# Token-mix inputs: the `time_maa` bias add moves from VectorE to an in-place ScalarE pass over four PSUM banks, and VectorE multiplies a whole bank by `xx`

A Trainium2 kernel in raw Bass, reviewed for correctness before it was run.

## The reference

~~~python
import numpy as np
import jax
import jax.numpy as jnp
def _softmax(x, axis=-1):
    return jax.nn.softmax(x, axis=axis)
def _gelu(x):
    return jax.nn.gelu(x, approximate=True)
def _silu(x):
    return jax.nn.silu(x)
def _sigmoid(x):
    return jax.nn.sigmoid(x)
def _layernorm(x, axis=-1, eps=1e-05):
    m = jnp.mean(x, axis=axis, keepdims=True)
    v = jnp.var(x, axis=axis, keepdims=True)
    return (x - m) / jnp.sqrt(v + eps)
def _scatter_add(tgt, idx, src, axis=0):
    return tgt.at[idx].add(src)
def _segment_sum(src, seg, n):
    return jax.ops.segment_sum(src, seg, n)
kernel_name = 'mk_seq_preln_d1_jaxref_r2_7beefe'
def setup_inputs(seed: int=0):
    np.random.seed(seed)
    _w = jnp.asarray
    def _L0_attn_setup():
        import jax, jax.numpy as jnp
        import numpy as np
        B, T, NE, H = (4, 512, 512, 16)
        HS = NE // H
        EPS = 0.00064
        def _forward(x, time_maa_x, time_maa, maa_w1, maa_w2, decay_w1, decay_w2, aaa_w1, aaa_w2, kkk_w1, kkk_w2, gate_w1, gate_w2, ma_w1, ma_w2, mk_w1, mk_w2, time_decay, time_faaaa, time_aaaaa, time_misc_a, time_misc_k, Wr, Wk, Wv, Wo, ln_w, ln_b):
            Bx, Tx, C = x.shape
            xx = jnp.pad(x, ((0, 0), (1, 0), (0, 0)))[:, :Tx] - x
            mix = x + xx * time_maa_x
            lo = jnp.tanh(jnp.einsum('btc,dc->btd', mix, maa_w1)).reshape(Bx, Tx, 4, 32)
            lo = jnp.einsum('btgk,gkc->gbtc', lo, maa_w2)
            xm = x[None] + xx[None] * (lo + time_maa)
            xrg, xwa, xk, xv = (xm[0], xm[1], xm[2], xm[3])
            r = xrg @ Wr.T
            g = jnp.tanh(xrg @ gate_w1.T) @ gate_w2
            k = xk @ Wk.T
            v = xv @ Wv.T
            w2 = jnp.tanh(xwa @ decay_w1.T) @ decay_w2
            w = -jax.nn.softplus(-(time_decay + w2)) - 0.5
            kk = k + jnp.tanh(xk @ kkk_w1.T) @ kkk_w2
            kkh = kk.reshape(Bx, Tx, H, HS)
            kk = (kkh / jnp.maximum(jnp.linalg.norm(kkh, axis=-1, keepdims=True), 1e-12)).reshape(Bx, Tx, C)
            a = jax.nn.sigmoid(time_aaaaa + xwa @ aaa_w1.T @ aaa_w2)
            ma = jax.nn.sigmoid(time_misc_a + xwa @ ma_w1.T @ ma_w2)
            k = k * ma + k * a * (1.0 - ma)
            mk = jax.nn.sigmoid(time_misc_k + xk @ mk_w1.T @ mk_w2)
            k = k * jnp.exp(w * mk)
            b = -kk * a
            def to_th(t):
                return t.reshape(Bx, Tx, H, HS).transpose(1, 0, 2, 3)
            qt, wt, kt, vt, at, bt = map(to_th, (r, w, k, v, kk, b))
            wt = jnp.exp(-jnp.exp(wt))
            def step(s, inp):
                q_, w_, k_, v_, a_, b_ = inp
                sa = jnp.einsum('bhij,bhj->bhi', s, a_)
                s = s * w_[:, :, None, :] + sa[..., None] * b_[:, :, None, :] + v_[..., None] * k_[:, :, None, :]
                return (s, jnp.einsum('bhij,bhj->bhi', s, q_))
            s0 = jnp.zeros((Bx, H, HS, HS), x.dtype)
            _, y = jax.lax.scan(step, s0, (qt, wt, kt, vt, at, bt))
            y = y.transpose(1, 0, 2, 3).reshape(Bx, Tx, C)
            yg = y.reshape(Bx, Tx, H, HS)
            mu = yg.mean(-1, keepdims=True)
            var = ((yg - mu) ** 2).mean(-1, keepdims=True)
            y = ((yg - mu) / jnp.sqrt(var + EPS)).reshape(Bx, Tx, C) * ln_w + ln_b
            rk = (r.reshape(Bx, Tx, H, HS) * k.reshape(Bx, Tx, H, HS) * time_faaaa.reshape(H, HS)).sum(-1, keepdims=True)
            y = y + (rk * v.reshape(Bx, Tx, H, HS)).reshape(Bx, Tx, C)
            return y * g @ Wo.T
        key = jax.random.key(seed)
        ks = jax.random.split(key, 30)
        def rn(k, shape, s):
            return jax.random.normal(k, shape, jnp.float32) * s
        d = {}
        d['x'] = jax.random.normal(ks[0], (B, T, NE), jnp.float32)
        d['time_maa_x'] = jax.random.uniform(ks[1], (NE,), jnp.float32)
        d['time_maa'] = jax.random.uniform(ks[2], (4, 1, 1, NE), jnp.float32)
        d['maa_w1'] = rn(ks[3], (128, NE), 0.02)
        d['maa_w2'] = rn(ks[4], (4, 32, NE), 0.02)
        d['decay_w1'] = rn(ks[5], (64, NE), 0.02)
        d['decay_w2'] = rn(ks[6], (64, NE), 0.02)
        d['aaa_w1'] = rn(ks[7], (16, NE), 0.02)
        d['aaa_w2'] = rn(ks[8], (16, NE), 0.02)
        d['kkk_w1'] = rn(ks[9], (16, NE), 0.02)
        d['kkk_w2'] = rn(ks[10], (16, NE), 0.02)
        d['gate_w1'] = rn(ks[11], (128, NE), 0.02)
        d['gate_w2'] = rn(ks[12], (128, NE), 0.02)
        d['ma_w1'] = rn(ks[13], (16, NE), 0.02)
        d['ma_w2'] = rn(ks[14], (16, NE), 0.02)
        d['mk_w1'] = rn(ks[15], (16, NE), 0.02)
        d['mk_w2'] = rn(ks[16], (16, NE), 0.02)
        d['time_decay'] = jnp.linspace(-6.5, -1.5, NE, dtype=jnp.float32)
        d['time_faaaa'] = rn(ks[17], (NE,), 0.02)
        d['time_aaaaa'] = rn(ks[18], (NE,), 0.02)
        d['time_misc_a'] = rn(ks[19], (NE,), 0.02)
        d['time_misc_k'] = rn(ks[20], (NE,), 0.02)
        d['Wr'] = rn(ks[21], (NE, NE), 0.5 / NE ** 0.5)
        d['Wk'] = rn(ks[22], (NE, NE), 0.05 / NE ** 0.5)
        d['Wv'] = rn(ks[23], (NE, NE), 0.5 / NE ** 0.5)
        d['Wo'] = rn(ks[24], (NE, NE), 1.0 / NE ** 0.5)
        d['ln_w'] = jnp.ones((NE,), jnp.float32)
        d['ln_b'] = jnp.zeros((NE,), jnp.float32)
        return d
    _L0_attn_in = _L0_attn_setup()
    def _L0_ffn_setup():
        import jax, jax.numpy as jnp
        import numpy as np
        B, S, IN, OUT = (4, 4096, 512, 512)
        EPS = 1e-06
        def _xla_quantized_matmul(x2d, weight_q, weight_scale):
            amax = jnp.max(jnp.abs(x2d), axis=-1, keepdims=True)
            x_scale = jnp.maximum(amax, EPS) / 127.0
            x_q = jnp.clip(jnp.round(x2d / x_scale), -128, 127).astype(jnp.int8)
            acc = jax.lax.dot_general(x_q, weight_q, (((1,), (1,)), ((), ())), preferred_element_type=jnp.int32)
            return acc.astype(jnp.float32) * x_scale * weight_scale[None, :]
        key = jax.random.key(seed)
        k1, k2, k3, k4 = jax.random.split(key, 4)
        x = jax.random.normal(k1, (B, S, IN), dtype=jnp.float32)
        weight_q = jax.random.randint(k2, (OUT, IN), -128, 128, dtype=jnp.int32).astype(jnp.int8)
        weight_scale = jax.random.uniform(k3, (OUT,), dtype=jnp.float32, minval=0.001, maxval=0.01)
        bias = jax.random.normal(k4, (OUT,), dtype=jnp.float32) * 0.01
        return {'x': x, 'weight_q': weight_q, 'weight_scale': weight_scale, 'bias': bias}
    _L0_ffn_in = _L0_ffn_setup()
    _d = {'L0_attn_x': _L0_attn_in['x'], 'L0_attn_time_maa_x': _L0_attn_in['time_maa_x'], 'L0_attn_time_maa': _L0_attn_in['time_maa'], 'L0_attn_maa_w1': _L0_attn_in['maa_w1'], 'L0_attn_maa_w2': _L0_attn_in['maa_w2'], 'L0_attn_decay_w1': _L0_attn_in['decay_w1'], 'L0_attn_decay_w2': _L0_attn_in['decay_w2'], 'L0_attn_aaa_w1': _L0_attn_in['aaa_w1'], 'L0_attn_aaa_w2': _L0_attn_in['aaa_w2'], 'L0_attn_kkk_w1': _L0_attn_in['kkk_w1'], 'L0_attn_kkk_w2': _L0_attn_in['kkk_w2'], 'L0_attn_gate_w1': _L0_attn_in['gate_w1'], 'L0_attn_gate_w2': _L0_attn_in['gate_w2'], 'L0_attn_ma_w1': _L0_attn_in['ma_w1'], 'L0_attn_ma_w2': _L0_attn_in['ma_w2'], 'L0_attn_mk_w1': _L0_attn_in['mk_w1'], 'L0_attn_mk_w2': _L0_attn_in['mk_w2'], 'L0_attn_time_decay': _L0_attn_in['time_decay'], 'L0_attn_time_faaaa': _L0_attn_in['time_faaaa'], 'L0_attn_time_aaaaa': _L0_attn_in['time_aaaaa'], 'L0_attn_time_misc_a': _L0_attn_in['time_misc_a'], 'L0_attn_time_misc_k': _L0_attn_in['time_misc_k'], 'L0_attn_Wr': _L0_attn_in['Wr'], 'L0_attn_Wk': _L0_attn_in['Wk'], 'L0_attn_Wv': _L0_attn_in['Wv'], 'L0_attn_Wo': _L0_attn_in['Wo'], 'L0_attn_ln_w': _L0_attn_in['ln_w'], 'L0_attn_ln_b': _L0_attn_in['ln_b'], 'L0_ffn_weight_q': _L0_ffn_in['weight_q'], 'L0_ffn_weight_scale': _L0_ffn_in['weight_scale'], 'L0_ffn_bias': _L0_ffn_in['bias']}
    _x0 = _d['L0_attn_x']
    _d['L0_attn_x'] = jax.random.normal(jax.random.fold_in(jax.random.key(seed), 1), (2, 4096, 512), dtype=_x0.dtype)
    del _x0
    return _d
def reference(L0_attn_x, L0_attn_time_maa_x, L0_attn_time_maa, L0_attn_maa_w1, L0_attn_maa_w2, L0_attn_decay_w1, L0_attn_decay_w2, L0_attn_aaa_w1, L0_attn_aaa_w2, L0_attn_kkk_w1, L0_attn_kkk_w2, L0_attn_gate_w1, L0_attn_gate_w2, L0_attn_ma_w1, L0_attn_ma_w2, L0_attn_mk_w1, L0_attn_mk_w2, L0_attn_time_decay, L0_attn_time_faaaa, L0_attn_time_aaaaa, L0_attn_time_misc_a, L0_attn_time_misc_k, L0_attn_Wr, L0_attn_Wk, L0_attn_Wv, L0_attn_Wo, L0_attn_ln_w, L0_attn_ln_b, L0_ffn_weight_q, L0_ffn_weight_scale, L0_ffn_bias):
    def _L0_attn_ref(x, time_maa_x, time_maa, maa_w1, maa_w2, decay_w1, decay_w2, aaa_w1, aaa_w2, kkk_w1, kkk_w2, gate_w1, gate_w2, ma_w1, ma_w2, mk_w1, mk_w2, time_decay, time_faaaa, time_aaaaa, time_misc_a, time_misc_k, Wr, Wk, Wv, Wo, ln_w, ln_b):
        import jax, jax.numpy as jnp
        import numpy as np
        B, T, NE, H = (4, 512, 512, 16)
        HS = NE // H
        EPS = 0.00064
        def _forward(x, time_maa_x, time_maa, maa_w1, maa_w2, decay_w1, decay_w2, aaa_w1, aaa_w2, kkk_w1, kkk_w2, gate_w1, gate_w2, ma_w1, ma_w2, mk_w1, mk_w2, time_decay, time_faaaa, time_aaaaa, time_misc_a, time_misc_k, Wr, Wk, Wv, Wo, ln_w, ln_b):
            Bx, Tx, C = x.shape
            xx = jnp.pad(x, ((0, 0), (1, 0), (0, 0)))[:, :Tx] - x
            mix = x + xx * time_maa_x
            lo = jnp.tanh(jnp.einsum('btc,dc->btd', mix, maa_w1)).reshape(Bx, Tx, 4, 32)
            lo = jnp.einsum('btgk,gkc->gbtc', lo, maa_w2)
            xm = x[None] + xx[None] * (lo + time_maa)
            xrg, xwa, xk, xv = (xm[0], xm[1], xm[2], xm[3])
            r = xrg @ Wr.T
            g = jnp.tanh(xrg @ gate_w1.T) @ gate_w2
            k = xk @ Wk.T
            v = xv @ Wv.T
            w2 = jnp.tanh(xwa @ decay_w1.T) @ decay_w2
            w = -jax.nn.softplus(-(time_decay + w2)) - 0.5
            kk = k + jnp.tanh(xk @ kkk_w1.T) @ kkk_w2
            kkh = kk.reshape(Bx, Tx, H, HS)
            kk = (kkh / jnp.maximum(jnp.linalg.norm(kkh, axis=-1, keepdims=True), 1e-12)).reshape(Bx, Tx, C)
            a = jax.nn.sigmoid(time_aaaaa + xwa @ aaa_w1.T @ aaa_w2)
            ma = jax.nn.sigmoid(time_misc_a + xwa @ ma_w1.T @ ma_w2)
            k = k * ma + k * a * (1.0 - ma)
            mk = jax.nn.sigmoid(time_misc_k + xk @ mk_w1.T @ mk_w2)
            k = k * jnp.exp(w * mk)
            b = -kk * a
            def to_th(t):
                return t.reshape(Bx, Tx, H, HS).transpose(1, 0, 2, 3)
            qt, wt, kt, vt, at, bt = map(to_th, (r, w, k, v, kk, b))
            wt = jnp.exp(-jnp.exp(wt))
            def step(s, inp):
                q_, w_, k_, v_, a_, b_ = inp
                sa = jnp.einsum('bhij,bhj->bhi', s, a_)
                s = s * w_[:, :, None, :] + sa[..., None] * b_[:, :, None, :] + v_[..., None] * k_[:, :, None, :]
                return (s, jnp.einsum('bhij,bhj->bhi', s, q_))
            s0 = jnp.zeros((Bx, H, HS, HS), x.dtype)
            _, y = jax.lax.scan(step, s0, (qt, wt, kt, vt, at, bt))
            y = y.transpose(1, 0, 2, 3).reshape(Bx, Tx, C)
            yg = y.reshape(Bx, Tx, H, HS)
            mu = yg.mean(-1, keepdims=True)
            var = ((yg - mu) ** 2).mean(-1, keepdims=True)
            y = ((yg - mu) / jnp.sqrt(var + EPS)).reshape(Bx, Tx, C) * ln_w + ln_b
            rk = (r.reshape(Bx, Tx, H, HS) * k.reshape(Bx, Tx, H, HS) * time_faaaa.reshape(H, HS)).sum(-1, keepdims=True)
            y = y + (rk * v.reshape(Bx, Tx, H, HS)).reshape(Bx, Tx, C)
            return y * g @ Wo.T
        return _forward(x, time_maa_x, time_maa, maa_w1, maa_w2, decay_w1, decay_w2, aaa_w1, aaa_w2, kkk_w1, kkk_w2, gate_w1, gate_w2, ma_w1, ma_w2, mk_w1, mk_w2, time_decay, time_faaaa, time_aaaaa, time_misc_a, time_misc_k, Wr, Wk, Wv, Wo, ln_w, ln_b)
    def _L0_ffn_ref(x, weight_q, weight_scale, bias):
        import jax, jax.numpy as jnp
        import numpy as np
        B, S, IN, OUT = (4, 4096, 512, 512)
        EPS = 1e-06
        def _xla_quantized_matmul(x2d, weight_q, weight_scale):
            amax = jnp.max(jnp.abs(x2d), axis=-1, keepdims=True)
            x_scale = jnp.maximum(amax, EPS) / 127.0
            x_q = jnp.clip(jnp.round(x2d / x_scale), -128, 127).astype(jnp.int8)
            acc = jax.lax.dot_general(x_q, weight_q, (((1,), (1,)), ((), ())), preferred_element_type=jnp.int32)
            return acc.astype(jnp.float32) * x_scale * weight_scale[None, :]
        orig_shape = x.shape
        x2d = x.reshape(-1, orig_shape[-1])
        out = _xla_quantized_matmul(x2d, weight_q, weight_scale)
        out = out.reshape(*orig_shape[:-1], out.shape[-1])
        out = out + bias
        return out
    x = L0_attn_x
    x = x + _L0_attn_ref(_layernorm(x, axis=-1), L0_attn_time_maa_x, L0_attn_time_maa, L0_attn_maa_w1, L0_attn_maa_w2, L0_attn_decay_w1, L0_attn_decay_w2, L0_attn_aaa_w1, L0_attn_aaa_w2, L0_attn_kkk_w1, L0_attn_kkk_w2, L0_attn_gate_w1, L0_attn_gate_w2, L0_attn_ma_w1, L0_attn_ma_w2, L0_attn_mk_w1, L0_attn_mk_w2, L0_attn_time_decay, L0_attn_time_faaaa, L0_attn_time_aaaaa, L0_attn_time_misc_a, L0_attn_time_misc_k, L0_attn_Wr, L0_attn_Wk, L0_attn_Wv, L0_attn_Wo, L0_attn_ln_w, L0_attn_ln_b)
    x = x + _L0_ffn_ref(_layernorm(x, axis=-1), L0_ffn_weight_q, L0_ffn_weight_scale, L0_ffn_bias)
    return x
_drawn_inputs = setup_inputs
def setup_inputs(seed=0):
    import zlib
    import numpy as np
    out = dict(_drawn_inputs(seed))
    spreads = {'L0_attn_ln_w': (1.0, 0.6), 'L0_attn_ln_b': (0.0, 0.638)}
    factors = {'L0_attn_time_maa_x': 8.0,
     'L0_attn_maa_w1': 6.639,
     'L0_attn_maa_w2': 6.648,
     'L0_attn_decay_w1': 37.709,
     'L0_attn_decay_w2': 36.016,
     'L0_attn_aaa_w1': 8.0,
     'L0_attn_aaa_w2': 8.0,
     'L0_attn_kkk_w1': 4.846,
     'L0_attn_kkk_w2': 4.516,
     'L0_attn_ma_w1': 8.0,
     'L0_attn_ma_w2': 8.0,
     'L0_attn_mk_w1': 8.0,
     'L0_attn_mk_w2': 8.0,
     'L0_attn_time_decay': 2.84,
     'L0_attn_time_faaaa': 200.0,
     'L0_attn_time_aaaaa': 54.899,
     'L0_attn_time_misc_a': 174.771,
     'L0_attn_time_misc_k': 38.044,
     'L0_ffn_bias': 61.57}
    for name, (base, spread) in spreads.items():
        noise = np.random.default_rng([zlib.crc32(name.encode()), seed]).standard_normal(out[name].shape)
        drawn = base * np.exp(spread * noise) if base else spread * noise
        out[name] = jnp.asarray(drawn.astype(out[name].dtype))
    for name, factor in factors.items():
        out[name] = (out[name] * factor).astype(out[name].dtype)
    return out
~~~

## The kernel before

This version passed the check below.

Parts that the change does not touch are left out, as marked.

~~~python
from contextlib import ExitStack
import concourse.bass as bass
from concourse import mybir
F32 = mybir.dt.float32
BF16 = mybir.dt.bfloat16
I32 = mybir.dt.int32
ALU = mybir.AluOpType
ACT = mybir.ActivationFunctionType
AX = mybir.AxisListType
P = 128
HS = 32
CHUNK = 32
HALF = CHUNK // 2
TB = 64
DECAY_SCALE = -0.6065306597126334
LN_EPS = 1e-5
GN_EPS = 64e-5
KK_FLOOR = 1e-24
SIG_FLOOR = 2.0 ** -60
SS_SCALE = 2.0 ** 20
LN_SS_SCALE = 20 * 0.6931471805599453
Q_EPS = 1e-6
ROUND = 1.5 * 2.0 ** 23
ONE_WA, ONE_MA, ONE_MK = 80, 112, 48
def count(i, per_tile, k):
    return i * per_tile + k
def rwkv_ffn_kernel(nc, a, out):
    B, T, C = a["x"].shape
    KB = C // P
    QH = P // HS
    NC = TB // CHUNK
    G = KB * B * NC
    GS = KB * B
    TOK = B * TB
    W = KB * TOK
    NT = T // TB
    assert TOK == P and W == 512 and C % P == 0
    with ExitStack() as ctx:
        def sb(name, shape, dt=F32):
            return ctx.enter_context(nc.sbuf_tensor(name, shape, dt))
        def sem(name):
            return ctx.enter_context(nc.semaphore(name))
# ... lines 43 to 53 left out
        AAA, MA, KKK, MK = range(4)
# ... lines 55 to 81 left out
        XWA, XK, XV, XRG = range(4)
# ... lines 83 to 113 left out
        streamed = sb("streamed", [P, 3, 2, G, CHUNK])
        first = sb("first", [P, G, 4, CHUNK])
        pw = sb("pw", [P, G, 2, CHUNK])
        pt = in_spare(G)
# ... lines 118 to 126 left out
        y_sb, yc = sb("y_sb", [P, W]), sb("yc", [P, W])
        ysq = sq
        gn_var = sb("gn_var", [P, G])
        gn_rstd = rn
        bn2, mv2, rs2 = sb("bn2", [P, 6]), sb("mv2", [P, 2]), sb("rs2", [P, 2])
        x2n = sb("x2n", [P, C])
        qs = sb("qs", [P, 3])
        q_bf = sb("q_bf", [P, C], BF16)
        qT = sb("qT", [P, KB, TOK], BF16)
        x2b = sb("x2b", [P, C])
        o_sb = sb("o_sb", [P, C])
        fb = [ctx.enter_context(nc.psum_tensor(f"bank{n}", [P, 512], F32)) for n in range(4)]
        bank_a, bank_b = (ctx.enter_context(nc.psum_tensor(f"bank_{n}", [P, 1024], F32)) for n in "ab")
        MIX_BANK = (1, 3, 2, 0)
        (x_loaded, res_loaded, stored, mix_loaded, project_loaded, loaded, zeroed, pool_const, const_done, masks_done,
         ffn_done) = (
            sem(n) for n in ("x_loaded", "res_loaded", "stored", "mix_loaded", "project_loaded", "loaded", "zeroed",
                             "pool_const", "const_done", "masks_done", "ffn_done"))
        (p_xT, p_lo, p_xm, p_hid, p_hg, p_z, p_gates, p_k, p_v, p_r) = (
            sem(f"p_{n}") for n in "xT lo xm hid hg z gates k v r".split())
        (v_st1, v_shift1, v_xx, v_mix, v_xm, v_w, v_cum, v_kk, v_sqT, v_kss, v_ss, v_rn, v_kkn, v_a, v_b,
         v_wm, v_k, v_q) = (
            sem(f"v_{n}") for n in
            "st1 shift1 xx mix xm w cum kk sqT kss ss rn kkn a b wm k q".split())
        (a_xn, a_carry, a_xT, a_lo, a_hid, a_hg, a_z, a_sig, a_a, a_ma, a_mk, a_k, a_sq, a_lnsig, a_p, a_pinv,
         a_lnss, a_rn, a_ew, a_v, a_r) = (
            sem(f"a_{n}") for n in
            "xn carry xT lo hid hg z sig a ma mk k sq lnsig p pinv lnss rn ew v r".split())
        g_rs1, g_xm, g_keep, g_kp, g_kz, g_kkp = (sem(f"g_{n}") for n in "rs1 xm keep kp kz kkp".split())
        (p_sb, p_sk, p_pw, p_t4, p_t, p_rhs, p_u, p_s, p_g) = (
            sem(f"p_{n}") for n in "sb sk pw t4 t rhs u s g".split())
        (v_vraw, v_vsum, v_vT, v_blT, v_klT, v_pm, v_km, v_e, v_ptT, v_sums, v_te, v_t4, v_tx,
         v_teT, v_t, v_rhs, v_state, v_rkv) = (
            sem(f"v_{n}") for n in
            "vraw vsum vT blT klT pm km e ptT sums te t4 tx teT t rhs state rkv".split())
        a_pw, a_u, a_y, a_g, a_b2, a_k2, a_vT2 = (sem(f"a_{n}") for n in "pw u y g b2 k2 vT2".split())
        g_qk, g_aqs, p_bonus = sem("g_qk"), sem("g_aqs"), sem("p_bonus")
        keys_moved, queries_moved = (sem(f"{n}_moved") for n in ("keys", "queries"))
        p_o, p_qT, p_ffn = (sem(f"p_{n}") for n in "o qT ffn".split())
        (v_ysqT, v_yvar, v_yrs, v_z1, v_yg, v_x2, v_st2, v_x2n, v_qs, v_q1, v_q2, v_ffn) = (
            sem(f"v_{n}") for n in "ysqT yvar yrs z1 yg x2 st2 x2n qs q1 q2 ffn".split())
        a_ysq, a_lnv, a_rstd, a_affine, a_qT = (sem(f"a_{n}") for n in "ysq lnv rstd affine qT".split())
        g_z3, g_rs2, g_x2b, g_out = (sem(f"g_{n}") for n in "z3 rs2 x2b out".split())
        x_tiles = a["x"].rearrange("b (n t) c -> n b t c", t=TB)
        out_tiles = out.rearrange("b (n t) c -> n b t c", t=TB)
        def rows(name):
            return a[name].rearrange("(k p) n -> p k n", p=P)
        R1 = a["decay_w1"].shape[1]
        R2 = a["aaa_w1"].shape[1]
        RG = a["maa_w2"].shape[1]
        LIN = 64
        assert R1 <= LIN and R2 <= 16 and RG == HS
        mix_loads = [(maa_x[:], a["time_maa_x"]), (maa[:], a["time_maa"]), (w_maa1[:], rows("maa_w1"))] + [
            (w_maa2[RG * g:RG * (g + 1), :], a["maa_w2"][g]) for g in range(4)]
        mix_padded_loads = [
            (w_hwa[:, :, 0:R1], rows("decay_w1")),
            (w_hwa[:, :, LIN:LIN + R2], rows("aaa_w1")),
            (w_hwa[:, :, LIN + HS:LIN + HS + R2], rows("ma_w1")),
            (w_hk[:, :, 0:R2], rows("kkk_w1")),
            (w_hk[:, :, HS:HS + R2], rows("mk_w1")),
        ]
        project_loads = [
            (w_k[:], rows("Wk")),
            (w_dec2[0:R1, :], a["decay_w2"]),
            (w_dec2[ONE_WA:ONE_WA + 1, :], a["time_decay"]),
            (w_wa2[LIN:LIN + R2, :], a["aaa_w2"]),
            (w_wa2[ONE_WA:ONE_WA + 1, :], a["time_aaaaa"]),
            (w_wa2[LIN + HS:LIN + HS + R2, :], a["ma_w2"]),
            (w_wa2[ONE_MA:ONE_MA + 1, :], a["time_misc_a"]),
            (w_k2[0:R2, :], a["kkk_w2"]),
            (w_k2[HS:HS + R2, :], a["mk_w2"]),
            (w_k2[ONE_MK:ONE_MK + 1, :], a["time_misc_k"]),
            (w_r[:], rows("Wr")), (w_v[:], rows("Wv")), (w_gate1[:], rows("gate_w1")),
        ]
        other_loads = [
# ... lines 202 to 205 left out
            (ffn_scale[:], a["weight_scale"].partition_broadcast(P)),
            (ffn_bias[:], a["bias"].partition_broadcast(P)),
            (w_o[:], rows("Wo")),
        ]
        MIX_LOADED = 16 * (len(mix_loads) + len(mix_padded_loads))
        PROJECT_LOADED = 16 * len(project_loads)
        LOADED = 16 * len(other_loads)
# ... lines 213 to 215 left out
        def two_heads(h):
            return slice(2 * HS * h, 2 * HS * h + 2 * HS)
        def pairs(bank):
            return bank[:].rearrange("p (g j t) -> p g j t", j=2, t=CHUNK)
        RHS, OUT, NEW, SOL = range(4)
# ... lines 221 to 224 left out
        POWERS = 3
        @block.sync
        def _(sp):
# ... lines 228 to 255 left out
            def move_queries(m):
                sp.wait_ge(g_aqs, count(m, 1, 1))
                sp.wait_ge(p_rhs, count(m, NC, 0))
                for pair in range(2):
# ... lines 260 to 287 left out
        def _(pool):
# ... lines 289 to 322 left out
            def masks():
# ... lines 324 to 339 left out
                nc.gpsimd.tensor_tensor(ident_half[:], ident32[:, 0:HALF], ident32[:, HALF:],
                                        ALU.add).then_inc(pool_const, 1)
                steps[0] += 1
                pool.wait_ge(pool_const, steps[0])
                nc.gpsimd.tensor_tensor(first[:, :, 1, HALF:], ident_half[:].unsqueeze(1).to_broadcast([P, G, HALF]),
                                        ident_half[:].unsqueeze(1).to_broadcast([P, G, HALF]),
                                        ALU.mult).then_inc(masks_done, 1)
            def by_chunk(t):
                return t[:].rearrange("p (g t) -> p g t", t=CHUNK)
            def mul(out_, in0, in1):
                return nc.gpsimd.tensor_tensor(out_, in0, in1, ALU.mult)
            def add(out_, in0, in1):
                return nc.gpsimd.tensor_tensor(out_, in0, in1, ALU.add)
            def norm_rstd(i):
                pool.wait_ge(v_st1, count(i, 3, 3))
                nc.gpsimd.tensor_tensor(rs1[:, 1:2], rs1[:, 0:1], minus_half[:], ALU.pow).then_inc(g_rs1, 1)
            def mixed_inputs(i, first, last):
                for n in range(first, last + 1):
                    pool.wait_ge(v_xm, count(i, 4, n + 1))
                    add(xm[n][:], xm[n][:], xT[:, :, :, 1:]).then_inc(g_xm, 1)
            def kept_keys(i):
                pool.wait_ge(v_k, count(i, 1, 0))
# ... lines 362 to 372 left out
            def bonus(m):
                pool.wait_ge(v_q, count(m, 1, 1))
                pool.wait_ge(v_k, count(m, 1, 1))
                pool.wait_ge(p_bonus, count(m, 1, 0))
                mul(qk, aq[:, 1], kt[:]).then_inc(g_qk, 1)
            def state_queries(m):
                pool.wait_ge(v_q, count(m, 1, 1))
# ... lines 380 to 382 left out
                mul(aq_state[:, 2], ident32[:].unsqueeze(1).to_broadcast([P, G, HS]),
                    whole.to_broadcast([P, G, HS])).then_inc(g_aqs, 1)
            def add_bonus(n):
                pool.wait_ge(a_affine, count(n, 1, 1))
                add(yc[:], yc[:], rkv[:]).then_inc(g_z3, 1)
            def norm2_rstd(n):
                pool.wait_ge(v_st2, count(n, 3, 3))
                nc.gpsimd.tensor_tensor(rs2[:, 1:2], rs2[:, 0:1], minus_half[:], ALU.pow).then_inc(g_rs2, 1)
            def residual_bias(n):
                pool.wait_ge(v_x2, count(n, 1, 1))
                add(x2b[:], xres[:], ffn_bias[:]).then_inc(g_x2b, 1)
            def finish_rows(n):
                pool.wait_ge(g_x2b, count(n, 1, 1))
                pool.wait_ge(v_ffn, count(n, 1, 1))
                add(o_sb[:], o_sb[:], x2b[:]).then_inc(g_out, 1)
            def tile_step(i, mix=True, project=True, solve=True, finish=True):
                j, m, n = i + 1, i - 1, i - 2
# ... lines 400 to 414 left out
                if mix:
                    mixed_inputs(j, XWA, XRG)
                if finish:
                    finish_rows(n)
            constants()
            tile_step(-1, project=False, solve=False, finish=False)
            masks()
            tile_step(0, solve=False, finish=False)
            pool.wait_ge(masks_done, 1)
            pool.wait_ge(loaded, LOADED)
            pool.wait_ge(ffn_done, 2)
            tile_step(1, finish=False)
            for i in range(2, NT - 1):
                tile_step(i)
            tile_step(NT - 1, mix=False)
            tile_step(NT, mix=False, project=False)
            tile_step(NT + 1, mix=False, project=False, solve=False)
        @block.scalar
        def _(act):
            def run(out_, in_, func, **kw):
                return nc.scalar.activation(out_, in_, func, **kw)
            def normalised(i):
                act.wait_ge(v_shift1, count(i, 1, 1))
                act.wait_ge(p_lo, count(i, 1, 0))
                run(xn[:], xin[:], ACT.Identity, scale=rs1[:, 1:2], bias=shift1[:]).then_inc(a_xn, 1)
            def front_transposed(i):
                act.wait_ge(g_xm, count(i, 4, 0))
                act.wait_ge(v_mix, count(i, 1, 0))
                run(xT[:, :, :, 0:1], xT[:, :, :, TB:TB + 1], ACT.Copy).then_inc(a_carry, 1)
                act.wait_ge(a_carry, count(i, 1, 1))
                act.wait_ge(p_xT, count(i, 1, 1))
                run(xT[:, :, :, 1:], fb[3][:].rearrange("p (k b t) -> p k b t", k=KB, b=B),
                    ACT.Copy).then_inc(a_xT, 1)
            def low_rank(i):
                act.wait_ge(p_lo, count(i, 1, 1))
                run(lo[:], fb[3][:, 0:TOK], ACT.Tanh).then_inc(a_lo, 1)
            def hidden(i, n):
                act.wait_ge(p_hid, count(i, 2, n + 1))
                if n == 0:
                    run(hid[0][0:LIN, :], fb[3][0:LIN, 0:TOK], ACT.Tanh)
                    run(hid[0][LIN:, :], fb[3][LIN:, 0:TOK], ACT.Identity, bias=one_wa[LIN:, :]).then_inc(a_hid, 1)
                else:
                    run(hid[1][0:HS, :], fb[2][0:HS, 0:TOK], ACT.Tanh)
                    run(hid[1][HS:, :], fb[2][HS:LIN, 0:TOK], ACT.Identity, bias=one_k[HS:LIN, :]).then_inc(a_hid, 1)
            def gate_hidden(i):
                act.wait_ge(p_hg, count(i, 1, 1))
                act.wait_ge(p_g, count(i, 1, 0))
                run(hid[2][:], fb[1][:, 0:TOK], ACT.Tanh).then_inc(a_hg, 1)
            def keys(i):
                act.wait_ge(p_k, count(i, 1, 1))
                act.wait_ge(g_kp, count(i, 1, 0))
                run(kraw[:], fb[0][:], ACT.Copy, scale=-1.0).then_inc(a_k, 1)
            def decay_gate(i):
                act.wait_ge(p_z, count(i, 1, 1))
                run(z[:], fb[0][:], ACT.Copy).then_inc(a_z, 1)
                run(sig[:], fb[0][:], ACT.Sigmoid).then_inc(a_sig, 1)
            def squares(i):
                act.wait_ge(v_kk, count(i, 1, 1))
                act.wait_ge(v_sqT, count(i, 1, 0))
                if i >= 2:
                    act.wait_ge(v_ysqT, count(i - 2, 1, 1))
                run(sq[:], kk[:], ACT.Square).then_inc(a_sq, 1)
            def a_gate(i):
                act.wait_ge(p_gates, count(i, 1, 1))
                act.wait_ge(v_b, count(i, 1, 0))
                run(ga[:], fb[0][:], ACT.Sigmoid, scale=-1.0).then_inc(a_a, 1)
            def ma_gate(i):
                act.wait_ge(p_gates, count(i, 1, 1))
                run(gma[:], fb[2][:], ACT.Sigmoid, scale=-1.0).then_inc(a_ma, 1)
            def mk_gate(i):
                act.wait_ge(p_gates, count(i, 1, 1))
                run(gmk[:], fb[3][:], ACT.Sigmoid).then_inc(a_mk, 1)
            def log_sigmoid(i):
                act.wait_ge(a_sig, count(i, 1, 1))
                act.wait_ge(v_w, count(i, 1, 0))
                run(lnsig[:], sig[:], ACT.Ln, bias=sig_floor[:]).then_inc(a_lnsig, 1)
            def log_squares(i):
                act.wait_ge(v_ss, count(i, 1, 1))
                run(kss[:], kss[:], ACT.Ln, scale=SS_SCALE).then_inc(a_lnss, 1)
            def exponentials(i):
                act.wait_ge(a_lnss, count(i, 1, 1))
                run(kss[:], kss[:], ACT.Exp, scale=-0.5, bias=ss_shift[:]).then_inc(a_rn, 1)
                act.wait_ge(v_cum, count(i, 1, 1))
                cum_c = cum[:].rearrange("p (g t) -> p g t", t=CHUNK)
                act.wait_ge(g_aqs, count(i, 1, 0))
                run(pinv[:, :, 0:CHUNK], cum_c, ACT.Exp, scale=DECAY_SCALE).then_inc(a_pinv, 1)
                run(pdec[:, :, 0:CHUNK], cum_c, ACT.Exp, scale=-DECAY_SCALE).then_inc(a_p, 1)
# ... lines 502 to 555 left out
            def log_variance(n):
                act.wait_ge(v_yvar, count(n, 1, 1))
                run(gn_var[:], gn_var[:], ACT.Ln, scale=1.0 / HS, bias=gn_eps[:]).then_inc(a_lnv, 1)
            def inverse_deviation(n):
                act.wait_ge(a_lnv, count(n, 1, 1))
                run(gn_var[:], gn_var[:], ACT.Exp, scale=-0.5).then_inc(a_rstd, 1)
            def head_affine(n):
                act.wait_ge(v_z1, count(n, 1, 1))
                for k in range(KB):
                    c = slice(k * TOK, (k + 1) * TOK)
                    ins = run(yc[:, c], yc[:, c], ACT.Identity, scale=ln_w[:, k:k + 1], bias=ln_b[:, k:k + 1])
                ins.then_inc(a_affine, 1)
            def quantised(n):
# ... lines 569 to 571 left out
            def tile_step(i, mix=True, project=True, solve=True, finish=True):
# ... lines 573 to 579 left out
                    squared_heads(n)
                if project:
                    ma_gate(i)
                    a_gate(i)
                    squares(i)
                    mk_gate(i)
                if solve:
                    power(m, 0)
                if finish:
                    log_variance(n)
                    inverse_deviation(n)
                if project:
                    decay_gate(i)
                if solve:
                    power(m, 1)
                if finish:
                    head_affine(n)
                if solve:
                    value_pairs(m)
                if project:
                    log_sigmoid(i)
                if mix:
                    normalised(j)
                if solve:
                    power(m, 2)
                if project:
                    values(i)
                if mix:
                    front_transposed(j)
                if project:
                    log_squares(i)
                    exp_tables()
                    key_decay(i)
                    exponentials(i)
                if mix:
                    low_rank(j)
                if project:
                    queries(i)
                if solve:
                    solution(m, 0)
                    output_gate(m)
                if project:
                    gate_hidden(i)
                if solve:
                    solution(m, 1)
                if finish:
                    quantised(n)
                if mix:
                    hidden(j, 0)
                    hidden(j, 1)
                if solve:
                    outputs(m, 0)
                    outputs(m, 1)
            act.wait_ge(const_done, 1)
            tile_step(-1, project=False, solve=False, finish=False)
            tile_step(0, solve=False, finish=False)
            act.wait_ge(ffn_done, 1)
            tile_step(1, finish=False)
            for i in range(2, NT - 1):
                tile_step(i)
            tile_step(NT - 1, mix=False)
            tile_step(NT, mix=False, project=False)
            tile_step(NT + 1, mix=False, project=False, solve=False)
        @block.vector
        def _(dve):
            V = nc.vector
            def tt(out_, in0, in1, op):
                return V.tensor_tensor(out_, in0, in1, op)
            def by_chunk(t):
                return t[:].rearrange("p (g t) -> p g t", t=CHUNK)
            def norm_input(i):
                dve.wait_ge(x_loaded, count(i, 32, 32))
                V.bn_stats(bn1[:], xin[:]).then_inc(v_st1, 1)
                dve.wait_ge(v_st1, count(i, 3, 1))
                V.memset(rs1[:], 0.0)
                V.bn_aggr(mv1[:], bn1[:]).then_inc(v_st1, 1)
                dve.wait_ge(v_st1, count(i, 3, 2))
                V.tensor_scalar(rs1[:, 0:1], mv1[:, 1:2], LN_EPS, None, ALU.add).then_inc(v_st1, 1)
            def norm_shift(i):
                dve.wait_ge(g_rs1, count(i, 1, 1))
                dve.wait_ge(a_xn, count(i, 1, 0))
                V.scalar_tensor_tensor(shift1[:], mv1[:, 0:1], -1.0, rs1[:, 1:2], ALU.mult,
                                       ALU.mult).then_inc(v_shift1, 1)
            def shift_mix(i):
                dve.wait_ge(a_xT, count(i, 1, 1))
                tt(xx[:], xT[:, :, :, 0:TB], xT[:, :, :, 1:], ALU.subtract).then_inc(v_xx, 1)
                dve.wait_ge(v_xx, count(i, 1, 1))
                for k in range(KB):
                    ins = V.scalar_tensor_tensor(mix[:, k], xx[:, k], maa_x[:, k:k + 1], xT[:, k, :, 1:],
                                                 ALU.mult, ALU.add)
                ins.then_inc(v_mix, 1)
            def mixed_inputs(i, first, last):
                for n in range(first, last + 1):
                    dve.wait_ge(p_xm, count(i, 1, 1))
                    g = (1, 2, 3, 0)[n]
                    bank = fb[MIX_BANK[n]]
                    for k in range(KB):
                        ins = V.scalar_tensor_tensor(
                            xm[n][:, k], bank[:, k * TOK:(k + 1) * TOK].rearrange("p (b t) -> p b t", b=B),
                            maa[:, g, k:k + 1], xx[:, k], ALU.add, ALU.mult)
                    ins.then_inc(v_xm, 1)
            def removal_keys(i):
                dve.wait_ge(p_gates, count(i, 1, 1))
                dve.wait_ge(a_k, count(i, 1, 1))
                tt(kk[:], fb[1][:], kraw[:], ALU.subtract).then_inc(v_kk, 1)
            def decay_sums(i):
                dve.wait_ge(a_sig, count(i, 1, 1))
                V.tensor_tensor_scan(cum[:, ::-1], chunk_reset[:], sig[:, ::-1], 0.0, ALU.mult,
                                     ALU.add).then_inc(v_cum, 1)
            def key_norm(i):
                dve.wait_ge(a_sq, count(i, 1, 1))
                V.transpose(by_chunk(rn), by_chunk(sq)).then_inc(v_sqT, 1)
                dve.wait_ge(v_sqT, count(i, 1, 1))
                V.tensor_reduce(kss[:], by_chunk(rn), AX.X, ALU.add).then_inc(v_kss, 1)
                dve.wait_ge(v_kss, count(i, 1, 1))
                V.tensor_scalar(kss[:], kss[:], KK_FLOOR, None, ALU.max).then_inc(v_ss, 1)
            def key_decay(i):
                dve.wait_ge(a_lnsig, count(i, 1, 1))
                tt(z[:], z[:], lnsig[:], ALU.min).then_inc(v_w, 1)
                dve.wait_ge(v_w, count(i, 1, 1))
                dve.wait_ge(a_mk, count(i, 1, 1))
                V.scalar_tensor_tensor(z[:], z[:], -0.5, gmk[:], ALU.add, ALU.mult).then_inc(v_wm, 1)
            def removal_directions(i):
                dve.wait_ge(a_rn, count(i, 1, 1))
                V.transpose(by_chunk(rn), kss[:].unsqueeze(2).to_broadcast([P, G, CHUNK])).then_inc(v_rn, 1)
                dve.wait_ge(v_rn, count(i, 1, 1))
                tt(kk[:], kk[:], rn[:], ALU.mult).then_inc(v_kkn, 1)
            def undecayed(i):
                dve.wait_ge(g_kkp, count(i, 1, 1))
                V.scalar_tensor_tensor(bt[:], by_chunk(ga), -1.0, kkp[:], ALU.add, ALU.mult).then_inc(v_b, 1)
                dve.wait_ge(g_keep, count(i, 1, 1))
                dve.wait_ge(g_kz, count(i, 1, 1))
                dve.wait_ge(g_qk, count(i, 1, 0))
                V.scalar_tensor_tensor(kt[:], by_chunk(kept), -1.0, kmod[:], ALU.add, ALU.mult).then_inc(v_k, 1)
            def decayed(i):
                dve.wait_ge(v_kkn, count(i, 1, 1))
                dve.wait_ge(a_p, count(i, 1, 1))
                dve.wait_ge(p_sk, count(i, 1, 0))
                dve.wait_ge(g_aqs, count(i, 1, 0))
                dve.wait_ge(g_qk, count(i, 1, 0))
                tt(aq[:, 0], by_chunk(kk), pdec[:, :, 0:CHUNK], ALU.mult).then_inc(v_a, 1)
                dve.wait_ge(a_r, count(i, 1, 1))
                tt(aq[:, 1], r_raw[:], pdec[:, :, 1:], ALU.mult).then_inc(v_q, 1)
            def token_major_values(m):
                dve.wait_ge(a_v, count(m, 1, 1))
                V.transpose(vT_raw, by_chunk(val)).then_inc(v_vraw, 1)
                dve.wait_ge(v_vraw, count(m, 1, 1))
                V.tensor_reduce(v_sum[:], vT_raw, AX.X, ALU.add).then_inc(v_vsum, 1)
                dve.wait_ge(v_vsum, count(m, 1, 1))
                dve.wait_ge(a_vT2, count(m, 1, 0))
                V.scalar_tensor_tensor(vT[:], v_sum[:].unsqueeze(2).to_broadcast([P, G, HS]), -1.0 / HS, vT_raw,
                                       ALU.mult, ALU.add).then_inc(v_vT, 1)
            def token_major_keys(m):
                dve.wait_ge(v_k, count(m, 1, 1))
                dve.wait_ge(p_sk, count(m, 1, 1))
                dve.wait_ge(keys_moved, count(m, 32, 0))
                V.transpose(km[:, 2], kt[:]).then_inc(v_klT, 1)
                V.transpose(first[:, :, 3, :], bt[:]).then_inc(v_blT, 1)
            def scores_b(m):
                dve.wait_ge(p_sb, count(m, 1, 1))
                tt(first[:, :, 0:3:2, :], pairs(bank_a), mask_b[:].unsqueeze(1).to_broadcast([P, G, 2, CHUNK]),
                   ALU.mult).then_inc(v_pm, 1)
                tt(first[:, :, 1, 0:HALF], pairs(bank_a)[:, :, 0, HALF:],
                   mask_half[:, 0:HALF].unsqueeze(1).to_broadcast([P, G, HALF]), ALU.mult).then_inc(v_e, 1)
                dve.wait_ge(v_pm, count(m, 1, 1))
                V.transpose(pt, first[:, :, 0, :]).then_inc(v_ptT, 1)
            def scores_k(m):
                dve.wait_ge(p_sk, count(m, 1, 1))
                dve.wait_ge(keys_moved, count(m, 32, 0))
                tt(km[:, 0:2].rearrange("p j g t -> p g j t"), pairs(bank_b), mask_k[:].unsqueeze(1).to_broadcast([P, G, 2, CHUNK]),
                   ALU.mult).then_inc(v_km, 1)
            def power(m, k):
                dve.wait_ge(p_pw, count(m, POWERS, k + 1))
                dve.wait_ge(a_pw, count(m, POWERS, k + 1))
                V.transpose(pt, pairs(bank_a)[:, :, 0, :]).then_inc(v_ptT, 1)
                before = first if k == 0 else pw
                tt(pw[:, :, 1, :], pairs(bank_a)[:, :, 1, :], before[:, :, 1, :], ALU.add).then_inc(v_sums, 1)
            def half_inverse(m):
                dve.wait_ge(p_t4, count(m, 1, 1))
                tt(te[:, :, HALF:], bank_a[:, 0:G * CHUNK].rearrange("p (g t) -> p g t", t=CHUNK)[:, :, 0:HALF],
                   pw[:, :, 1, 0:HALF], ALU.add).then_inc(v_te, 1)
                tt(pw[:, :, 1, HALF:], bank_a[:, 0:G * CHUNK].rearrange("p (g t) -> p g t", t=CHUNK)[:, :, HALF:],
                   pw[:, :, 1, HALF:], ALU.add).then_inc(v_t4, 1)
                dve.wait_ge(v_te, count(m, 1, 1))
                V.transpose(pt, te).then_inc(v_teT, 1)
                dve.wait_ge(v_t4, count(m, 1, 1))
                tt(tx[:].rearrange("p g (a t) -> p g a t", a=2),
                   pw[:, :, 1, HALF:].unsqueeze(2).to_broadcast([P, G, 2, HALF]),
                   mask_half[:].rearrange("p (a t) -> p a t", a=2).unsqueeze(1).to_broadcast([P, G, 2, HALF]),
                   ALU.mult).then_inc(v_tx, 1)
            def inverse(m):
                dve.wait_ge(p_t, count(m, 1, 1))
                dve.wait_ge(v_tx, count(m, 1, 1))
                tt(tx[:, :, HALF:], bank_a[:, 0:G * HALF].rearrange("p (g t) -> p g t", t=HALF), tx[:, :, HALF:],
                   ALU.add).then_inc(v_t, 1)
            def right_hand_sides(m, c):
                dve.wait_ge(p_rhs, count(m, NC, c + 1))
# ... lines 777 to 783 left out
            def bonus(m):
                dve.wait_ge(p_bonus, count(m, 1, 1))
                dve.wait_ge(a_v, count(m, 1, 1))
                dve.wait_ge(g_z3, count(m, 1, 0))
                tt(rkv[:], fb[3][:], val[:], ALU.mult).then_inc(v_rkv, 1)
            def head_variance(n):
                dve.wait_ge(a_ysq, count(n, 1, 1))
                V.transpose(by_chunk(gn_rstd), by_chunk(ysq)).then_inc(v_ysqT, 1)
                dve.wait_ge(v_ysqT, count(n, 1, 1))
                V.tensor_reduce(gn_var[:], by_chunk(gn_rstd), AX.X, ALU.add).then_inc(v_yvar, 1)
            def head_norm(n):
                dve.wait_ge(a_rstd, count(n, 1, 1))
                V.transpose(by_chunk(gn_rstd), gn_var[:].unsqueeze(2).to_broadcast([P, G, CHUNK])).then_inc(v_yrs, 1)
                dve.wait_ge(v_yrs, count(n, 1, 1))
                tt(yc[:], y_sb[:], gn_rstd[:], ALU.mult).then_inc(v_z1, 1)
            def gate_heads(n):
                dve.wait_ge(g_z3, count(n, 1, 1))
                dve.wait_ge(a_g, count(n, 1, 1))
                tt(yc[:], yc[:], gate[:], ALU.mult).then_inc(v_yg, 1)
            def residual(n):
                dve.wait_ge(p_o, count(n, 1, 1))
                dve.wait_ge(res_loaded, count(n, 32, 32))
                tt(xres[:], fb[0][:], xres[:], ALU.add).then_inc(v_x2, 1)
                dve.wait_ge(v_x2, count(n, 1, 1))
                V.bn_stats(bn2[:], xres[:]).then_inc(v_st2, 1)
# ... lines 809 to 811 left out
                dve.wait_ge(v_st2, count(n, 3, 2))
                V.tensor_scalar(rs2[:, 0:1], mv2[:, 1:2], LN_EPS, None, ALU.add).then_inc(v_st2, 1)
            def quantiser(n):
                dve.wait_ge(g_rs2, count(n, 1, 1))
                V.tensor_scalar(x2n[:], xres[:], mv2[:, 0:1], rs2[:, 1:2], ALU.subtract, ALU.mult).then_inc(v_x2n, 1)
                dve.wait_ge(v_x2n, count(n, 1, 1))
                V.tensor_reduce(qs[:, 0:1], x2n[:], AX.X, ALU.max, apply_absolute_value=True).then_inc(v_qs, 1)
                dve.wait_ge(v_qs, count(n, 3, 1))
                V.tensor_scalar(qs[:, 1:2], qs[:, 0:1], Q_EPS, 1.0 / 127.0, ALU.max, ALU.mult).then_inc(v_qs, 1)
                dve.wait_ge(v_qs, count(n, 3, 2))
                V.reciprocal(qs[:, 2:3], qs[:, 1:2]).then_inc(v_qs, 1)
            def quantised_rows(n):
                dve.wait_ge(v_qs, count(n, 3, 3))
                V.tensor_scalar(x2n[:], x2n[:], qs[:, 2:3], ROUND, ALU.mult, ALU.add).then_inc(v_q1, 1)
                dve.wait_ge(v_q1, count(n, 1, 1))
                V.tensor_scalar(q_bf[:], x2n[:], ROUND, 127.0, ALU.subtract, ALU.min).then_inc(v_q2, 1)
            def feed_forward(n):
                dve.wait_ge(p_ffn, count(n, 1, 1))
                V.scalar_tensor_tensor(o_sb[:], fb[1][:], qs[:, 1:2], ffn_scale[:], ALU.mult,
                                       ALU.mult).then_inc(v_ffn, 1)
            def tile_step(i, mix=True, project=True, solve=True, finish=True):
                j, m, n = i + 1, i - 1, i - 2
# ... lines 834 to 915 left out
        def _(pe):
            mm = nc.tensor.matmul
            def full(bank, weights, x, blocks, n=TOK):
                for o in blocks:
                    for k in range(KB):
                        ins = mm(bank[:, o * n:(o + 1) * n], weights[:, k, o * P:(o + 1) * P],
                                 x[:, k].rearrange("p b t -> p (b t)"), start=(k == 0), stop=(k == KB - 1))
                return ins
            def second(bank, weights, hidden, blocks):
                for o in blocks:
                    ins = mm(bank[:, o * TOK:(o + 1) * TOK], weights[:, o * P:(o + 1) * P], hidden[:],
# ... lines 927 to 930 left out
            ALL = systems([(g, g) for g in range(G)])
# ... lines 932 to 950 left out
            def mixed_inputs(i):
# ... lines 952 to 959 left out
                for o in range(KB):
                    for n in (XWA, XK, XV, XRG):
                        g = quad((1, 2, 3, 0)[n])
                        ins = mm(fb[MIX_BANK[n]][:, o * TOK:(o + 1) * TOK], w_maa2[g, o * P:(o + 1) * P], lo[g, :],
                                 start=True, stop=True)
                ins.then_inc(p_xm, 1)
            def hidden(i, n):
                x, w = ((xm[XWA], w_hwa), (xm[XK], w_hk))[n]
                pe.wait_ge(g_xm, count(i, 4, n + 1))
                pe.wait_ge(v_xm, count(i, 4, n + 2))
                full(fb[(3, 2)[n]], w, x, [0]).then_inc(p_hid, 1)
            def keys(i, blocks):
                if blocks[0] == 0:
                    pe.wait_ge(g_xm, count(i, 4, XK + 1))
                    pe.wait_ge(v_xm, count(i, 4, XRG + 1))
                ins = full(fb[0], w_k, xm[XK], blocks)
                if blocks[-1] == KB - 1:
# ... lines 977 to 994 left out
            def queries(i, blocks):
                if blocks[0] == 0:
                    pe.wait_ge(g_xm, count(i, 4, XRG + 1))
                    pe.wait_ge(a_ma, count(i, 1, 1))
                ins = full(fb[2], w_r, xm[XRG], blocks)
                if blocks[-1] == KB - 1:
                    ins.then_inc(p_r, 1)
            def gate_hidden(i):
                pe.wait_ge(a_v, count(i, 1, 1))
                full(fb[1], w_gate1, xm[XRG], [0]).then_inc(p_hg, 1)
            def values(i, blocks):
                if blocks[0] == 0:
                    pe.wait_ge(g_xm, count(i, 4, XV + 1))
                    pe.wait_ge(v_kk, count(i, 1, 1))
                ins = full(fb[1], w_v, xm[XV], blocks)
# ... lines 1010 to 1015 left out
            def bonus(m):
                pe.wait_ge(g_qk, count(m, 1, 1))
                pe.wait_ge(a_mk, min(count(m + 1, 1, 1), NT))
                for k in range(KB):
                    ins = mm(fb[3][:, k * TOK:(k + 1) * TOK], w_bonus[:, k],
                             qk[:, k * B * NC:(k + 1) * B * NC].rearrange("p g t -> p (g t)"), start=True, stop=True)
                ins.then_inc(p_bonus, 1)
            def scores(bank, keys_):
                for n, g, q in head_pairs([(g, g) for g in range(G)]):
                    ins = mm(bank[q, 64 * n:64 * n + 64], both(keys_[q, g]),
# ... lines 1026 to 1100 left out
            def quantised(n):
                pe.wait_ge(v_q2, count(n, 1, 1))
                pe.wait_ge(v_xm, min(count(n + 3, 4, XWA + 1), 4 * NT))
                pe.wait_ge(a_hg, min(count(n + 2, 1, 1), NT))
                for k in range(KB):
# ... lines 1106 to 1192 left out
def kernel(**inputs):
# ... lines 1194 to 1217 left out
    for n, v in laid.items():
        arrays[f"in_{n}"] = v
        args[n] = nc.dram_tensor(f"in_{n}", v.shape, mybir.dt.from_np(v.dtype), kind="ExternalInput").ap()
    out = nc.dram_tensor("out", laid["x"].shape, F32, kind="ExternalOutput").ap()
# ... lines 1222 to 1225 left out
~~~

## The change

The four mixed inputs are `x + xx * (lo + time_maa)`. Before, VectorE formed `(lo + time_maa) * xx` with four `scalar_tensor_tensor` instructions per input, sixteen per tile. Now ScalarE adds the per-channel `maa` column to each 128-column block of the four banks in place and raises the new semaphore `a_xm` once per bank. VectorE then needs one 512-wide multiply per input, so its instruction count drops and the adds move to another engine.

~~~diff
--- before.py
+++ after.py
@@ -159,9 +159,9 @@
          v_teT, v_t, v_rhs, v_state, v_rkv) = (
             sem(f"v_{n}") for n in
             "vraw vsum vT blT klT pm km e ptT sums te t4 tx teT t rhs state rkv".split())
         a_pw, a_u, a_y, a_g, a_b2, a_k2, a_vT2 = (sem(f"a_{n}") for n in "pw u y g b2 k2 vT2".split())
-        g_qk, g_aqs, p_bonus = sem("g_qk"), sem("g_aqs"), sem("p_bonus")
+        g_qk, g_aqs, p_bonus, a_xm = sem("g_qk"), sem("g_aqs"), sem("p_bonus"), sem("a_xm")
         keys_moved, queries_moved = (sem(f"{n}_moved") for n in ("keys", "queries"))
         p_o, p_qT, p_ffn = (sem(f"p_{n}") for n in "o qT ffn".split())
         (v_ysqT, v_yvar, v_yrs, v_z1, v_yg, v_x2, v_st2, v_x2n, v_qs, v_q1, v_q2, v_ffn) = (
             sem(f"v_{n}") for n in "ysqT yvar yrs z1 yg x2 st2 x2n qs q1 q2 ffn".split())
@@ -447,8 +447,17 @@
                     ACT.Copy).then_inc(a_xT, 1)
             def low_rank(i):
                 act.wait_ge(p_lo, count(i, 1, 1))
                 run(lo[:], fb[3][:, 0:TOK], ACT.Tanh).then_inc(a_lo, 1)
+            def mixed_bias(i, first, last):
+                for n in range(first, last + 1):
+                    act.wait_ge(p_xm, count(i, 1, 1))
+                    g = (1, 2, 3, 0)[n]
+                    bank = fb[MIX_BANK[n]]
+                    for k in range(KB):
+                        c = slice(k * TOK, (k + 1) * TOK)
+                        ins = run(bank[:, c], bank[:, c], ACT.Identity, bias=maa[:, g, k:k + 1])
+                    ins.then_inc(a_xm, 1)
             def hidden(i, n):
                 act.wait_ge(p_hid, count(i, 2, n + 1))
                 if n == 0:
                     run(hid[0][0:LIN, :], fb[3][0:LIN, 0:TOK], ACT.Tanh)
@@ -612,8 +621,11 @@
                     key_decay(i)
                     exponentials(i)
                 if mix:
                     low_rank(j)
+                    mixed_bias(j, XWA, XWA)
+                    mixed_bias(j, XK, XV)
+                    mixed_bias(j, XRG, XRG)
                 if project:
                     queries(i)
                 if solve:
                     solution(m, 0)
@@ -669,16 +681,11 @@
                                                  ALU.mult, ALU.add)
                 ins.then_inc(v_mix, 1)
             def mixed_inputs(i, first, last):
                 for n in range(first, last + 1):
-                    dve.wait_ge(p_xm, count(i, 1, 1))
-                    g = (1, 2, 3, 0)[n]
+                    dve.wait_ge(a_xm, count(i, 4, n + 1))
                     bank = fb[MIX_BANK[n]]
-                    for k in range(KB):
-                        ins = V.scalar_tensor_tensor(
-                            xm[n][:, k], bank[:, k * TOK:(k + 1) * TOK].rearrange("p (b t) -> p b t", b=B),
-                            maa[:, g, k:k + 1], xx[:, k], ALU.add, ALU.mult)
-                    ins.then_inc(v_xm, 1)
+                    tt(xm[n][:], bank[:].rearrange("p (k b t) -> p k b t", k=KB, b=B), xx[:], ALU.mult).then_inc(v_xm, 1)
             def removal_keys(i):
                 dve.wait_ge(p_gates, count(i, 1, 1))
                 dve.wait_ge(a_k, count(i, 1, 1))
                 tt(kk[:], fb[1][:], kraw[:], ALU.subtract).then_inc(v_kk, 1)
~~~

## The check

The check is the build for the chip, then a run in the instruction-level simulator with its race detector on. The run must end, and the outputs must be finite and agree with the reference within bounds. The ways it can end:

A. it passes
B. a data race: two accesses to the same memory (SBUF, PSUM or DRAM) that nothing orders, a PSUM bank conflict among them
C. a semaphore race: a wait that different increments can meet, or an increment or clear that is not ordered with a wait and can change what the wait sees
D. deadlock or hang: instructions wait on each other for ever, whether the build finds the cycle, the simulator stops, or the run times out
E. NaN or inf turns up in an output or on the way
F. wrong values: finite, but they differ from the reference by more than the check allows
G. a read of memory that was never written or still holds another tile's data, or an access out of bounds
H. the build refuses the kernel: no space, an operand or instruction that the hardware rules do not allow, or a check of the builder such as low-precision accumulation
I. the chip stops the program with an error

## The review, before the run

**Highest risk: where ScalarE now blocks.** `mixed_bias(j, ...)` sits directly after `low_rank(j)` and before `queries(i)`, with j = i + 1. It begins with `act.wait_ge(p_xm, count(i, 1, 1))`, called with j. ScalarE runs its program in order. Nothing that leads to `p_xm(j)` may therefore depend on ScalarE's later work in that step, such as `queries(i)`, `solution(m, 0)`, `output_gate(m)`, `gate_hidden(i)`.

`p_xm(j)` is raised only after the PE has written all four banks of `MIX_BANK = (1, 3, 2, 0)`. PE's own waits in `mixed_inputs` are not shown, so they are inferred here from the use of each bank.

- **fb[2].** The gates of tile i write it and ScalarE reads it in `ma_gate`. PE `queries(i)` writes it next, guarded only by `a_ma`. ScalarE `queries(i)` then drains it, giving `a_r`. The XV mix and `hidden(j, 1)` also use it.
  - If the mix came before PE `queries(i)`, that function would need `v_xm(j, XV + 1)`, and it has no such wait. The mix should therefore come after.
  - PE must then be ordered after ScalarE's read of r before overwriting fb[2], by `a_r(i)` or something derived from it. The old kernel passed the race detector, so such an order existed. `a_lo(j)` cannot supply it, because ScalarE ran `low_rank(j)` before `queries(i)`.
- **fb[1].** `gate_hidden(i)` on PE waits only for `a_v(i)`, so it should directly follow the values. It reads `xm[XRG]` of tile i, which VectorE overwrites after `p_xm(j)`. The mix should therefore come after it and need `a_hg(i)`. ScalarE raises `a_hg(i)` later still, after `solution(m, 0)` and `output_gate(m)`.

**Trip by trip.**
- `tile_step(-1)` has mix only. `low_rank(0)`, the mix, `mixed_bias(0)` and `hidden(0, *)` all proceed. `p_xm` = 1 and `a_xm` = 4.
- `tile_step(0)` has mix and project. ScalarE finishes `low_rank(1)` and waits for `p_xm >= 2`.
- PE holds `mixed_inputs(1)` until r of tile 0 has left fb[2], that is `a_r >= 1`, and until `a_hg >= 1`.
- Both increments lie behind ScalarE's blocked wait. VectorE's `decayed(0)` also waits for `a_r`. The cycle closes on the first step that has both parts.

Before the change, ScalarE went straight from `low_rank(j)` to `queries(i)` and on to `gate_hidden(i)`. VectorE alone waited for `p_xm`, so there was no cycle.

**Checked and found safe.**
- `a_xm` has one producer, with four increments per tile. The wait `count(i, 4, n + 1)` matches the order XWA, XK, XV, XRG.
- Each bank goes PE, `p_xm`, ScalarE, `a_xm`, VectorE, `v_xm`, PE. The Trainium skill's PSUM page makes overlapping access by two engines to one bank and quadrant an error. Here VectorE touches a bank only after ScalarE has finished it.
- Overwriting `xm[n]` keeps its old protection, since `a_xm` follows `p_xm`.
- `maa` comes from the same `mix_loads` as `w_maa2`, which PE must have waited for. `p_xm` carries that order to ScalarE.
- Shapes: the bank's 512 columns split as k=4, b=2, t=64, matching `xx` and `xm[n]`. Slice `c` is the block the old code used for channel column k.
- VectorE has one PSUM and one SBUF tensor input. ScalarE writes fp32 to PSUM.
- `ACT.Identity` with a bias column is already used in `head_affine`. The arithmetic is the same add then multiply.

**Least trusted place:** the three `mixed_bias` calls in ScalarE's `tile_step`, ahead of `queries(i)` and `gate_hidden(i)`. Placed after `gate_hidden(i)`, they would avoid both of these bank cycles, though the hidden PE order would still need checking. The remaining doubt is that PE's `tile_step` is not visible.

Chances: A 9%, B 3%, C 1%, D 83%, E 0.5%, F 1.5%, G 0.5%, H 1%, I 0.5%.

Forecast: D.

## The result

The version deadlocked.

~~~text
DeadlockException: Deadlock detected!
simulate(): machine quiescent with 26 timeline(s) still parked — deadlock:
  core 0 I-12282: parked on SemWait { wait: SyncWait { sync_type: semaphore, id: 203, ant_name: Some("a_xm"), wait_mode: sem_ge_imm, wait_value: Some(5), wait_reg: None }, receive_overhead_ns: 7 }
  core 0 I-12284: parked on DeviceAcquire { device: Engine { engine: DVE, component: WAIT_STAGE }, role: OTHER, parts: DeviceParts { mask: 65535, mode: 0 } }
  core 0 I-12286: parked on DeviceAcquire { device: Engine { engine: DVE, component: WAIT_STAGE }, role: OTHER, parts: DeviceParts { mask: 65535, mode: 0 } }
  core 0 I-12288: parked on DeviceAcquire { device: Engine { engine: DVE, component: WAIT_STAGE }, role: OTHER, parts: DeviceParts { mask: 65535, mode: 0 } }
  core 0 I-12290: parked on DeviceAcquire { device: Engine { engine: DVE, component: WAIT_STAGE }, role: OTHER, parts: DeviceParts { mask: 65535, mode: 0 } }
  core 0 I-12293: parked on DeviceAcquire { device: Engine { engine: DVE, component: WAIT_STAGE }, role: OTHER, parts: DeviceParts { mask: 65535, mode: 0 } }
  core 0 I-1546: parked on SemWait { wait: SyncWait { sync_type: semaphore, id: 125, ant_name: Some("v_xm"), wait_mode: sem_ge_imm, wait_value: Some(5), wait_reg: None }, receive_overhead_ns: 35 }
  core 0 I-1548: parked on DeviceAcquire { device: Engine { engine: Pool, component: WAIT_STAGE }, role: OTHER, parts: DeviceParts { mask: 65535, mode: 0 } }
  core 0 I-1550: parked on DeviceAcquire { device: Engine { engine: Pool, component: WAIT_STAGE }, role: OTHER, parts: DeviceParts { mask: 65535, mode: 0 } }
  core 0 I-1552: parked on DeviceAcquire { device: Engine { engine: Pool, component: WAIT_STAGE }, role: OTHER, parts: DeviceParts { mask: 65535, mode: 0 } }
  core 0 I-1555: parked on DeviceAcquire { device: Engine { engine: Pool, component: WAIT_STAGE }, role: OTHER, parts: DeviceParts { mask: 65535, mode: 0 } }
  core 0 I-22229: parked on SemWait { wait: SyncWait { sync_type: semaphore, id: 144, ant_name: Some("a_hg"), wait_mode: sem_ge_imm, wait_value: Some(1), wait_reg: None }, receive_overhead_ns: 12 }
  core 0 I-4043: parked on SemWait { wait: SyncWait { sync_type: semaphore, id: 113, ant_name: Some("p_xm"), wait_mode: sem_ge_imm, wait_value: Some(2), wait_reg: None }, receive_overhead_ns: 8 }
  core 0 I-4044: parked on DeviceAcquire { device: Engine { engine: Activation, component: WAIT_STAGE }, role: OTHER, parts: DeviceParts { mask: 65535, mode: 0 } }
[cut]
~~~

## The repair

A later version passed the same check. Against the failing version:

~~~diff
--- before.py
+++ after.py
@@ -616,28 +616,29 @@
                 if mix:
                     front_transposed(j)
                 if project:
                     log_squares(i)
                     exp_tables()
                     key_decay(i)
                     exponentials(i)
                 if mix:
                     low_rank(j)
+                if project:
+                    queries(i)
+                if solve:
+                    solution(m, 0)
+                    output_gate(m)
+                if project:
+                    gate_hidden(i)
+                if mix:
                     mixed_bias(j, XWA, XWA)
                     mixed_bias(j, XK, XV)
                     mixed_bias(j, XRG, XRG)
-                if project:
-                    queries(i)
-                if solve:
-                    solution(m, 0)
-                    output_gate(m)
-                if project:
-                    gate_hidden(i)
                 if solve:
                     solution(m, 1)
                 if finish:
                     quantised(n)
                 if mix:
                     hidden(j, 0)
                     hidden(j, 1)
                 if solve:
                     outputs(m, 0)
~~~

## Which parts matter

Each of these was run through the same check:

- only the part of the repair at lines 625 to 627 (from `mixed_bias(j, XWA, XWA)`) of the failing version: deadlocked, as before
- only the part of the repair at lines 635 to 635 (from `if solve:`) of the failing version: failed with a data race ("PsumBankConflict: PSUM bank conflict (core 0): Activation READ(bank1) and the earlier DVE READ(bank1) both use PSUM bank 1, partitions 0-31, and nothing orders them: the earlier instruction is DVE instruction #11 and engine Activation is only synchronized with DVE instructions through #10. Two engines may not access one 2048-byte PSUM bank within the same 32-partition quadrant at the same time, reads included and whether or not their bytes overlap (here partitions 0-127 on DVE and 0-127 on Activation): the bank is one single-ported RAM per partition and ")

## Why

**The cycle.** The fault is the place of the three `mixed_bias(j, ...)` calls in ScalarE's `tile_step`, directly after `low_rank(j)`. They block ScalarE on `act.wait_ge(p_xm, count(i, 1, 1))` for tile j, ahead of `queries(i)`, `solution(m, 0)`, `output_gate(m)` and `gate_hidden(i)` of the same step. `gate_hidden(i)` raises `a_hg`.

Counted out:

- `tile_step(-1, project=False, ...)` runs the mix of tile 0 only. No `gate_hidden` stands in it. `p_xm` reaches 1 and `a_xm` reaches 4.
- `tile_step(0, ...)` has i = 0 and j = 1. ScalarE's code order is `low_rank(1)`, `mixed_bias(1, ...)`, `queries(0)`, `gate_hidden(0)`; solve is off.
- `mixed_bias(1, XWA, XWA)` waits for `p_xm` >= count(1, 1, 1) = 2. The message shows this wait as I-4043.
- The only increment that could bring `a_hg` to 1 is in `gate_hidden(0)`, later in the same in-order program.
- I-22229 is parked on `a_hg` >= 1. PE, which raises `p_xm`, is most likely the one held there: for the cycle to close it must be held on something behind ScalarE's wait. PE's printed `quantised` asks for at least 3 (n >= 0, NT = 4096 / 64 = 64), so this wait is in left-out lines. The value fits count(1, 1, 0) in PE's mix of tile 1, which writes fb[1], the bank ScalarE's `gate_hidden(0)` reads.

On that reading ScalarE waits for `p_xm` = 2, PE waits for `a_hg` = 1 before raising it, and ScalarE raises `a_hg` only after its own wait.

The other parked waits follow. VectorE's `mixed_inputs(1)` waits for `a_xm` >= count(1, 4, 1) = 5, and Pool's waits for `v_xm` >= 5. Before the change only VectorE waited for `p_xm` in the printed code, so ScalarE could reach `gate_hidden(0)`.

**The repair.** It moves the three calls below `gate_hidden(i)`. `a_hg(i)` is then raised before ScalarE waits for `p_xm(j)`. No wait is dropped or loosened, so this cures the cycle and does not merely silence the check. `hidden(j, 0)` still follows `mixed_bias`, as it must, since its input needs `a_xm(j)`.

**The parts.** The line numbers read the repair as a deletion at 625 to 627 and an insertion before 635.

- The deletion alone leaves no producer of `a_xm`, so VectorE cannot pass its wait. It deadlocked, as the run shows, though on this reading for a different reason.
- The insertion alone calls `mixed_bias` twice per tile. After the first pass `a_xm` lets VectorE read `bank1` (MIX_BANK[0] = 1), and nothing orders that read before ScalarE's second pass. This fits the `PsumBankConflict` between "Activation READ(bank1) and the earlier DVE READ(bank1)". It can appear in `tile_step(-1)`, before the cycle can close.

Both halves are needed, because together they are one move. `queries(i)`, `solution(m, 0)` and `output_gate(m)` keep their order among themselves; the diff shows them moved only because of how it is laid out.

**Not settled.** The engine of I-22229 is not printed, nor are the PE lines with that wait, and the list of parked instructions is cut. Placing the calls between `queries(i)` and `gate_hidden(i)` was not run; by the argument above it would still leave `a_hg` behind the wait.

## On a chip

Yes: ScalarE and PE would each wait for an increment that stands behind the other's wait, so the kernel would hang until the execution timeout. This rests on the printed code, on the parked waits in the message (PE's own wait is inferred from them) and on the Trainium skill's page on debugging hangs, which gives an unsatisfiable set of semaphore waits as a kernel-level cause; no chip run is shown.

## The review in hindsight

The review forecast D and was right. The deciding step was to ask what ScalarE still owed in program order when it blocked: "The mix should therefore come after it and need `a_hg(i)`. ScalarE raises `a_hg(i)` later still". It reconstructed a PE wait it could not see from who reads and writes fb[1], and it named `tile_step(0)` as the first step where the cycle closes. The parked waits `p_xm` >= 2, `a_hg` >= 1 and `a_xm` >= 5 agree with its counts. Its proposed place, after `gate_hidden(i)`, is the place the repair uses.

One detail can be read as more than the evidence shows. "PE holds `mixed_inputs(1)` until r of tile 0 has left fb[2], that is `a_r >= 1`, and until `a_hg >= 1`" reads as two separate waits, though the review had marked PE's waits as inferred and had allowed for an order derived from `a_r`. If that was PE, a separate wait on `a_r` >= 1 ahead of the `a_hg` one would have parked it first, since `a_r` was stuck at 0 too. No separate wait was needed: `a_hg(0)` comes after `a_r(0)` in ScalarE's program, so it already implies it. This does not affect the forecast.

## What to carry to other kernels

When a stage moves to another engine, it brings its wait into that engine's in-order program. List every increment that stands after the new wait in that program, and check that whoever satisfies the wait does not need one of them, directly or through the reuse of a PSUM bank. For a prefetching step such as j = i + 1, check that the wait for the next tile stands after every read of the current tile that must free a bank the wait's producer overwrites, then count out the first trip in which both parts run.
